# A change to a kernel

A Trainium2 kernel in raw Bass. Each change is traced through the code before it is run; then its result is given, and at the end why.

## The inputs

The reference program's inputs, by name, type and shape:

~~~text
x: float32 [16, 512, 256]
ctx_512: float32 [16, 1601, 128]
g_xattn: float32 [1]
g_ffn: float32 [1]
L0_xattn_Wk: float32 [256, 256]
L0_xattn_bk: float32 [256]
L0_xattn_Wq: float32 [256, 256]
L0_xattn_bq: float32 [256]
L0_xattn_Wv: float32 [256, 256]
L0_xattn_bv: float32 [256]
L0_xattn_Wck: float32 [128, 256]
L0_xattn_bck: float32 [256]
L0_xattn_Wcq: float32 [256, 256]
L0_xattn_bcq: float32 [256]
L0_xattn_Wcv: float32 [128, 256]
L0_xattn_bcv: float32 [256]
L0_xattn_Wp: float32 [256, 256]
L0_xattn_bp: float32 [256]
L0_ffn_Wg: float32 [256, 32]
L0_ffn_W1: float32 [32, 256, 128]
L0_ffn_W2: float32 [32, 128, 256]
L0_ffn_W3: float32 [32, 256, 128]
L0_ffn_Ws1: float32 [256, 256]
L0_ffn_Ws2: float32 [256, 256]
L0_ffn_Ws3: float32 [256, 256]
~~~

## The kernel

This version passes the check below. Parts that the changes do not touch are left out, as marked.

~~~python
from contextlib import ExitStack
import numpy as np
import concourse.bass as bass
from concourse import mybir
F32 = mybir.dt.float32
BF16 = mybir.dt.bfloat16
I32 = mybir.dt.int32
U32 = mybir.dt.uint32
ALU = mybir.AluOpType
ACT = mybir.ActivationFunctionType
AX = mybir.AxisListType
PARTS = "PFMLX"
class Event:
    def __init__(self, sem, by=1, **events):
        self.sem, self.by = sem, by
# ... lines 16 to 42 left out
    def wait_ge(self, ev, part, i, alone=False):
        key = (ev, part)
        if self.seen.get(key, -(10**9)) >= i:
            return
        self.seen[key] = i
        value = part.start(ev) + i * ev.by
        if isinstance(value, int) and value <= 0:
            return
        assert isinstance(value, int) or (ev.n["P"] + ev.n["F"] + i) > 0
        self.e.wait_ge(ev.sem, value)
        if (self.alone or alone) and not isinstance(value, int):
            self.e.sem_inc(self.spare, 1)
def limits(B):
    tokens = 512 * B
    pairs, E, GR = 4 * tokens, 32, 256
    cap = 4 * pairs // E
    stride = cap + GR
    groups = -(-((pairs + E * (GR - 1)) // GR) // 4) * 4
    dump = E * stride
    return tokens, cap, stride, groups, dump
ROW = 256 + 1 + 32
T, C, TC, CC, H, D = 512, 256, 1601, 128, 16, 16
NQ, KC = T // 128, C // 128
NCT = (TC + 127) // 128
REST = TC - 128 * (NCT - 1)
VE = D + 1
VW = 8 * VE
E, K = 32, 4
# ... lines 71 to 77 stand in the diff
    ch, r = divmod(n, SLOTS // 2)
    v, r = divmod(r, NCT + NQ)
    return (ch, v, "cross", r) if r < NCT else (ch, v, "self", r - NCT)
def shape_of(kind, kt):
    if kind == "cross":
        return (128 if kt < NCT - 1 else REST), 0, kt, T + 128 * kt
# ... lines 84 to 99 left out
ROUTE = ([("fetch",), ("soft_a",), ("soft_b",)] + [(f, k) for k in range(K) for f in ("choose_a", "choose_b")]
         + [("rank",), ("pick",), ("rows_a",), ("rows_b",)])
SCATTER = [("scatter", q, k) for q in range(NQ) for k in range(K)]
DEFERRED = ("split", "value", "shift", "outproj", "hidden", "shared")
def plan(kind):
    if kind == "P":
        return [[x] for x in [("trans", "ln1", kc) for kc in range(KC)] + split_items(0) + stack_items(0) + stack_items(1) + value_items(0)
# ... lines 107 to 114 stand in the diff
            out[at + n].append(it)
            load[at + n] += cost
    def fill(lo, hi, items, costs):
        level = (sum(costs) + sum(load[lo:hi])) / (hi - lo)
        i, due = 0, 0.0
        for n in range(lo, hi):
            due += level - load[n]
            while i < len(items) and (due >= costs[i] / 2 or n == hi - 1):
                out[n].append(items[i])
                due -= costs[i]
                i += 1
    fin, more = kind in "ML", kind in "FM"
    quad, early = HALF // 2, 6
    deal(0, (2, 3, 5, 7, 9), value_items(1), 1.35)
    deal(0, (12, 16, 20), stack_items(2), 0.0)
    deal(0, (50, 54, 58), stack_items(3), 0.0)
    if fin:
        deal(0, (8, 24, 28, 29, 30, 31, 37, 39, 40, 41), FINISH[:10], 0.9)
        deal(0, (43, 46), FINISH[10:12], 2.9)
        deal(0, (49, 50, 51, 52), FINISH[12:], 0.8)
    if more:
        deal(0, (42, 54, 47, 53, 55, 56), [("load_x",), ("load_ctx",), ("stats1",), ("norm1",)]
             + [("trans", "ln1", kc) for kc in range(KC)], 0.5)
        deal(0, (57, 60, 63, 66, 69, 72, 75), split_items(0), 1.8)
        deal(HALF, range(24, 41, 4), value_items(0), 1.35)
        deal(HALF, range(47, 66, 3), split_items(1), 1.8)
    if fin:
        deal(HALF, (9, 10, 11, 12, 13, 14, 15, 16, 17, 18, 19, 22, 23, 24, 25), ROUTE, 1.0)
        deal(HALF, range(28, 28 + len(SCATTER)), SCATTER, 0.0)
# ... lines 144 to 149 stand in the diff
    for q in range(1, 5 if more else 4):
        fill(at, quad * q - early, *max_items(q % 4))
        at = quad * q - early
        deal(at, (0, 1), [("whole", q % 4), ("shift", q % 4)], 0.3)
    return [sorted(here, key=lambda it: it[0] in DEFERRED) for here in out]
BANKS = {"trans": 1, "split": 1, "value": 1, "own": 1, "cross": 1, "rest": 1, "shift": 1, "outproj": 1, "router": 1,
         "hidden": 2, "shared": 1, "rank": 1, "spread": 2, "table": 1}
PLACES = (((0, 2), (11, 16)), ((2, 5), (16, 21)), ((5, 8), (21, 27)), ((8, 11), (27, 32)))
class Plan:
    def __init__(self, kind):
# ... lines 160 to 162 left out
        for here in self.items:
            for it in here:
                for i in range(BANKS.get(it[0], 0)):
                    self.bank[it, i], self.turn[it, i], self.number[it, i] = n % RB, self.uses[n % RB] + 1, n + 1
                    self.uses[n % RB] += 1
# ... lines 168 to 174 stand in the diff
    SCALE = 1.0 / float(np.sqrt(D))
    EPS = 1e-5
    with ExitStack() as ctx:
        def sb(name, shape, dt=F32):
            return ctx.enter_context(nc.sbuf_tensor(name, shape, dt))
# ... lines 180 to 186 left out
        wg = sb("wg", [128, KC, E])
# ... lines 188 to 198 left out
        QW, KW = 4 * 2 * T, 4 * (T + TC + 1)
        cut = lambda at, n: stacks[:, at:at + n].rearrange("p (h c) -> p h c", h=4)
# ... lines 201 to 203 left out
        SW = T + TC - 2 * 512 + 1
# ... lines 205 to 208 left out
        xt = sb("xt", [128, KC, T])
        ct = sb("ct", [128, TC])
        yg = sb("yg", [128, 2, T])
        oc = sb("oc", [128, 2, T])
        num = sb("num", [128, 2, T])
        den = sb("den", [128, 2, T])
# ... lines 215 to 220 left out
        lgt = sb("lgt", [128, NQ, E])
# ... lines 222 to 224 left out
        ps = ctx.enter_context(nc.psum_tensor("scores", [128, SB, 512], F32))
        pm = ctx.enter_context(nc.psum_tensor("ring", [128, RB, 512], F32))
        po = ctx.enter_context(nc.psum_tensor("outs", [128, 512], F32))
        xr = ct[:, 0:NQ * C].rearrange("p (q c) -> p q c", c=C)
        cnt = sb("cnt", [128, E])
        down = sb("down", [128, E])
# ... lines 231 to 237 stand in the diff
        xs = split[0][:, 0:2 * NQ * ROW].bitcast(F32)
        xs3 = xs.rearrange("p (q c) -> p q c", c=ROW)
        room = split[1][:, :].bitcast(F32)
        cuts = np.cumsum([0, K * NQ * E, K * NQ * E] + 3 * [NQ * E] + 4 * [K * NQ] + [3 * NQ, NQ * E // 2]).tolist()
        hot, pick, sm, eq, place, best, wt, rowf, ok, tot = (room[:, a:b] for a, b in zip(cuts[:10], cuts[1:11]))
        mem = room[:, cuts[10]:cuts[11]].bitcast(BF16)
# ... lines 244 to 256 stand in the diff
        spare_rows = dump + T * K
        v3 = lambda a: a.rearrange("p (q e) -> p q e", e=E)
        v4 = lambda a: a.rearrange("p (k f) -> p k f", k=K)
        by_q = lambda a: a.unsqueeze(2).broadcast_to([128, NQ, E])
        by_e = lambda a: a.unsqueeze(1).broadcast_to([128, NQ, E])
        def event(name, by=1, **n):
            return Event(ctx.enter_context(nc.semaphore(f"s_{name}")), by, **n)
# ... lines 264 to 267 left out
        ring = event("ring", **{k: p.entries for k, p in PLANS.items()})
# ... lines 269 to 279 left out
        guess = event("guess", P=1, F=1, M=2, L=1, X=1)
        ln1 = event("ln1", P=4, F=4, M=4)
        xn2 = event("xn2", M=4, L=4, X=4)
        inverse = event("inverse", **each(4))
        routed = event("routed", M=40, L=40, X=40)
# ... lines 285 to 294 stand in the diff
        mixed = event("mixed", **each(4))
        narrow = event("narrow", 16, **each(4))
        inv_out = event("inv_out", 16, **each(4))
        spread = event("spread", 16, **each(4))
        packed = event("packed", 4 * 16, **each(4))
        scattered = event("scattered", 16, M=16, L=16, X=16)
        loaded = event("loaded", 16, P=LOADS)
# ... lines 302 to 310 left out
        xn_out = event("xn_out", 16, M=1, L=1, X=1)
        x1_out = event("x1_out", 16, M=1, L=1, X=1)
# ... lines 313 to 319 stand in the diff
            ev.n["P"] = 1
        spare = {e: ctx.enter_context(nc.semaphore(f"spare_{e}")) for e in ("pe", "act", "dve", "pool", "sp")}
        def full(eng, part, it, i=0):
            eng.wait_ge(ring, part, PLANS[part.kind].number[it, i])
        def read(eng, part, it, i=0, **how):
            p = PLANS[part.kind]
            eng.wait_ge(freed[p.bank[it, i]], part, p.turn[it, i], **how)
        def bank_of(part, it, i=0):
            return PLANS[part.kind].bank[it, i]
        def free_of(part, it, i=0):
            return freed[bank_of(part, it, i)].sem
        def split_of(ch, kind):
            i, wt_, n0, n, at = {
                "cq": (2, wcq, 0, T, 0), "q": (0, wq, 0, T, T),
                "k": (1, wk, 0, T, 0), "ck0": (3, wck, 0, 512, T),
# ... lines 335 to 340 stand in the diff
        next_of = lambda part: 0 if part.kind == "P" else part.b + 1
        shift_no = lambda part, g: 1 if part.kind == "P" else g or 4
# ... lines 343 to 345 left out
        def pe_program(eng):
# ... lines 347 to 351 left out
            def scores(part, n, pair):
                ch, v, kind, kt = slot_of(n)
                m, q0, _, k0 = shape_of(kind, kt)
                qc = 0 if kind == "cross" else T
                g = 2 * ch + v
                for p in range(2):
# ... lines 358 to 362 left out
                    eng.matmul(ps[0:m, k, q0:T], kst[g][0:KR + 2, j, k0:k0 + m],
                               qst[g][0:KR + 2, j, qc + q0:qc + T], start=True, stop=True).then_inc(scored.sem, 1)
            def weighted(part, n):
                ch, v, kind, kt = slot_of(n % SLOTS)
                m, q0, vi, _ = shape_of(kind, kt)
# ... lines 368 to 380 left out
                for j in range(4):
                    hl = 4 * v + j
                    mm = eng.matmul(po[32 * j:32 * j + 32, q0:T], vt[ch][0:m, VW * vi + VE * hl:VW * vi + VE * hl + 32],
                                    prob[0:m, n % 2, j, q0:T], start=kt == 0, stop=last)
                    if j == 3:
                        mm.then_inc(summed.sem, 1)
            def item(part, it):
# ... lines 388 to 433 left out
                elif what == "cross":
# ... lines 435 to 437 left out
                    eng.matmul(dst, qst[g][0:KR, j, 128 * qt:128 * qt + 128],
                               kst[g][0:KR, j, T + 512 * of:T + 512 * of + 512], start=True, stop=True).then_inc(ring.sem, 1)
                elif what == "rest":
# ... lines 441 to 443 left out
                    for qt in range(NQ):
                        mm = eng.matmul(dst[:, 66 * qt:66 * qt + 66], qst[g][0:KR, j, 128 * qt:128 * qt + 128],
                                        kst[g][0:KR, j, T + TC - 66:T + TC], start=True, stop=True)
                        if qt == NQ - 1:
                            mm.then_inc(ring.sem, 1)
                elif what == "own":
# ... lines 450 to 453 left out
                    eng.matmul(dst[:, 0:n], qst[g][0:KR, j, T + 128 * qt:T + n], kst[g][0:KR, j, 0:n], start=True, stop=False)
# ... lines 455 to 468 left out
                elif what == "router":
# ... lines 470 to 472 left out
                    for q in range(NQ):
                        for kc in range(KC):
                            mm = eng.matmul(dst[:, E * q:E * q + E], xt[:, kc, 128 * q:128 * q + 128], wg[:, kc, :],
# ... lines 476 to 495 left out
                elif what == "spread":
                    for i in range(2):
                        dst = take(part, it, i)
                        pe.wait_ge(copied, part, 0)
# ... lines 500 to 506 stand in the diff
                    pe.wait_ge(routed, part, 30)
                    for q in range(NQ + 1):
                        for p in range(min(q, NQ - 1) + 1):
                            mm = eng.matmul(dst[:, E * q:E * q + E], (tri if p == q else ones)[:, :], mem[:, E * p:E * p + E],
# ... lines 511 to 525 left out
                    if n or not part.first:
                        weighted(part, n - 1)
            start = Part("P", 0, B - 2)
            pe.wait_ge(loaded, start, LOADS)
            pe.wait_ge(consts, start, CONSTS)
            pe.wait_ge(setup, start, 4)
            run(start)
            pe.wait_ge(oned, start, 8)
            run(Part("F", 0, B - 2))
            for b in range(1, B - 1):
                run(Part("M", b, B - 2))
            run(Part("L", B - 1, B - 2))
            left = Part("X", B - 1, B - 2)
            weighted(left, -1)
# ... lines 540 to 545 stand in the diff
                for p in range(2):
                    i, j = 4 * n + 2 * pair + p, 2 * pair + p
                    act.wait_ge(scored, part, i + 1)
                    act.wait_ge(summed, part, n - 1)
                    eng.activation(prob[0:m, n % 2, j, q0:T], ps[0:m, i % SB, q0:T], ACT.Exp, scale=SCALE).then_inc(exped.sem, 1)
# ... lines 551 to 617 left out
            act.wait_ge(consts, start, CONSTS)
            for g in range(4):
                flat = kst[g][KR:KR + 2, :, :].rearrange("p h c -> p (h c)")
                n = KW // 128 * 128
                eng.dma_start(flat[:, 0:n].rearrange("p (a c) -> p a c", c=128),
                              ones[0:2, :].unsqueeze(1).broadcast_to([2, n // 128, 128])).then_inc(oned.sem, 16)
                eng.dma_start(flat[:, n:KW], ones[0:2, 0:KW - n]).then_inc(oned.sem, 16)
            act.wait_ge(loaded, start, LOADS)
            eng.activation(gates[:, :], gates[:, :], ACT.Tanh).then_inc(gated.sem, 1)
            act.wait_ge(consts, start, CONSTS)
            act.wait_ge(setup, start, 4)
            run(start)
            run(Part("F", 0, B - 2))
            for b in range(1, B - 1):
                run(Part("M", b, B - 2))
            run(Part("L", B - 1, B - 2))
            left = Part("X", B - 1, B - 2)
            outs(left, -1)
            run(left)
        def dve_program(eng):
            dve = Engine(eng, spare["dve"])
            def row_stats(part, src, which):
# ... lines 640 to 646 left out
                eng.tensor_scalar(var[:, :], mv[:, :, 1], EPS, None, ALU.add).then_inc(ln.sem, 1)
                dve.wait_ge(ln, part, at + 9)
                dve.wait_ge(newton, part, 16 * (stats_no(part, which) - 1))
                eng.tensor_scalar(rstd[:, :].bitcast(I32), var[:, :].bitcast(I32), -0.5, float(0x5F3759DF), ALU.mult, ALU.add
# ... lines 651 to 662 left out
            def tables(part):
                done = [0]
                def then(op):
                    op.then_inc(tabled.sem, 1)
                    done[0] += 1
# ... lines 668 to 677 stand in the diff
                a, o, n = gend, gtmp, 1
                while n < E:
                    then(eng.tensor_tensor(o[:, n:E], a[:, n:E], a[:, 0:E - n], ALU.add))
                    then(eng.tensor_copy(o[:, 0:n], a[:, 0:n]))
                    a, o, n = o, a, 2 * n
                last = a[:, E - 1:E]
                then(eng.tensor_scalar(gcl, gid, 1.0, last, ALU.add, ALU.min))
                then(eng.tensor_scalar(gcl, gcl, -1.0, None, ALU.add))
                then(eng.tensor_tensor(le, per(a), bc(gcl), ALU.is_le))
                then(eng.tensor_tensor(les, le, per(a), ALU.mult))
                then(eng.tensor_reduce(tab[:, 0, :], le, AX.X, ALU.add))
                then(eng.tensor_reduce(tmp[:, 0, :], les, AX.X, ALU.max))
                then(eng.tensor_tensor(tmp[:, 0, :], gcl, tmp[:, 0, :], ALU.subtract))
                then(eng.tensor_scalar(tmp[:, 0, :], tmp[:, 0, :], 256.0, None, ALU.mult))
                then(eng.tensor_scalar(tmp[:, 1, :], tab[:, 0, :], float(stride), None, ALU.mult))
                then(eng.tensor_tensor(tab[:, 1, :], tmp[:, 0, :], tmp[:, 1, :], ALU.add))
                then(eng.tensor_scalar(tmp[:, 0, :], gid, last, None, ALU.is_ge))
                then(eng.tensor_scalar(tmp[:, 1, :], tab[:, 1, :], -1.0, float(spare_rows), ALU.mult, ALU.add))
                then(eng.tensor_tensor(tmp[:, 1, :], tmp[:, 1, :], tmp[:, 0, :], ALU.mult))
                then(eng.tensor_tensor(tab[:, 1, :], tab[:, 1, :], tmp[:, 1, :], ALU.add))
            def item(part, it):
# ... lines 699 to 724 left out
                elif what == "router":
                    full(dve, part, it)
                    eng.tensor_copy(lgt[:, :, :], pm[:, bank_of(part, it), 0:E * NQ].rearrange("p (q e) -> p q e", e=E)
# ... lines 728 to 736 left out
                elif what == "soft_b":
                    dve.wait_ge(soft, part, 1)
                    step(part, 3, lambda: eng.tensor_reduce(tot[:, NQ:2 * NQ], v3(sm), AX.X, ALU.add))
# ... lines 740 to 743 left out
                    eng.tensor_scalar(xs3[:, :, C:C + 1], token[:, :].unsqueeze(2), float(T * fin_of(part)), None, ALU.add
# ... lines 745 to 763 left out
                elif what == "spread":
# ... lines 765 to 770 left out
                    dve.wait_ge(spread, part, -1)
                    eng.tensor_tensor(num[:, :, :], num[:, :, :], den[:, :, :], ALU.mult).then_inc(mixed.sem, 1)
                    dve.wait_ge(mixed, part, -1)
                    eng.tensor_tensor(yg[:, 1, :], num[:, 0, :], num[:, 1, :], ALU.add).then_inc(mixed.sem, 1)
                elif what == "table":
                    tables(part)
                    full(dve, part, it)
                    eng.tensor_copy(tabt[0:2 * NC2, :], pm[0:2 * NC2, bank_of(part, it), 0:128]).then_inc(free_of(part, it), 1)
                elif what == "rank":
# ... lines 780 to 783 left out
                    eng.tensor_tensor(cnt[:, :], cnt[:, :], src[:, E * NQ:E * NQ + E], ALU.add).then_inc(free_of(part, it), 1)
# ... lines 785 to 798 left out
            def second(part, it):
                what = it[0]
                if what == "split":
# ... lines 802 to 806 left out
                    eng.scalar_tensor_tensor(out=rest[:, no % 2, 0:n], in0=pm[:, bank_of(part, it), 0:n], scalar=bcol[:, i, ch:ch + 1],
                                             in1=first, op0=ALU.add, op1=ALU.subtract).then_inc(free_of(part, it), 1)
# ... lines 809 to 814 left out
                elif what == "value":
# ... lines 816 to 821 left out
                    for i in range(nk):
                        op = eng.tensor_tensor(
                            vt[ch][0:n, VW * (k0 + i):VW * (k0 + i + 1)].rearrange("p (h e) -> p h e", e=VE)[:, :, 0:D],
                            src[:, 128 * i:128 * i + 128].rearrange("p (h d) -> p h d", d=D),
                            (bvb if k0 >= NCT else bcvb)[0:n, cs].rearrange("p (h d) -> p h d", d=D), ALU.add)
                        if i == nk - 1:
                            op.then_inc(free_of(part, it), 1)
                elif what == "outproj":
# ... lines 830 to 832 left out
                    eng.scalar_tensor_tensor(out=xr[:, q, :], in0=pm[:, bank_of(part, it), 0:C], scalar=gates[:, 0:1], in1=xr[:, q, :],
                                             op0=ALU.mult, op1=ALU.add).then_inc(free_of(part, it), 1)
# ... lines 835 to 838 left out
                elif what == "hidden":
# ... lines 840 to 842 left out
                    eng.scalar_tensor_tensor(out=sig_g[:, 1, :], in0=sig_g[:, 0, :], scalar=1.0, in1=pm[:, bank_of(part, it), :],
                                             op0=ALU.add, op1=ALU.mult).then_inc(free_of(part, it), 1)
# ... lines 845 to 848 left out
                elif what == "shared":
# ... lines 850 to 853 left out
                    eng.scalar_tensor_tensor(out=xr[:, q, :], in0=pm[:, bank_of(part, it), 0:C], scalar=gates[:, 1:2], in1=xr[:, q, :],
                                             op0=ALU.mult, op1=ALU.add).then_inc(free_of(part, it), 1)
# ... lines 856 to 874 left out
            start = Part("P", 0, B - 2)
            item(start, ("stats1",))
            item(start, ("norm1",))
            for c in range(2):
                eng.memset(vt[c][:, :], 1.0).then_inc(setup.sem, 1)
            eng.memset(table[:, :], 0).then_inc(setup.sem, 1)
            dve.wait_ge(loaded, start, LOADS)
            dve.wait_ge(gated, start, 1)
            eng.tensor_scalar(bpt[:, :], bpt[:, :], gates[:, 0:1], None, ALU.mult).then_inc(setup.sem, 1)
            dve.wait_ge(setup, start, 4)
            dve.wait_ge(consts, start, CONSTS)
            run(start)
            run(Part("F", 0, B - 2))
            for b in range(1, B - 1):
                run(Part("M", b, B - 2))
            run(Part("L", B - 1, B - 2))
            run(Part("X", B - 1, B - 2))
        def pool_program(eng):
            pool = Engine(eng, spare["pool"], alone=True)
            def inverse_root(part, which):
                at = 16 * (stats_no(part, which) - 1)
                pool.wait_ge(guess, part, stats_no(part, which))
                for i in range(4):
# ... lines 898 to 902 left out
                    eng.tensor_scalar(newt[:, :], newt[:, :], -0.5, 1.5, ALU.mult, ALU.add).then_inc(newton.sem, 1)
                    pool.wait_ge(newton, part, at + 4 * i + 3)
                    eng.tensor_tensor(rstd[:, :], rstd[:, :], newt[:, :], ALU.mult).then_inc(newton.sem, 1)
            def mask(part, n):
                ch, v, kind, kt = slot_of(n)
                if kind == "self":
                    q0 = 128 * kt
                    pool.wait_ge(exped, part, 4 * n + 4)
                    eng.affine_select(out=prob[:, n % 2, :, q0:q0 + 128], in_=prob[:, n % 2, :, q0:q0 + 128],
                                      compare_op=ALU.is_ge, fill=0.0, base=0, pattern=[[0, 4], [1, 128]],
                                      channel_multiplier=-1).then_inc(masked.sem, 1)
            def sums(part, n):
# ... lines 915 to 919 left out
                if part.kind != "X":
                    pool.wait_ge(inv_out, part, g)
                    eng.dma_start(dsum[:, :], bass.AP(oc[:, :, :].tensor, D * 2 * T, [[32 * 2 * T, 4], [32, 32], [1, 32]])
# ... lines 923 to 926 left out
            def inverses_out(part, g):
                pool.wait_ge(inverse, part, g + 1)
                pool.wait_ge(spread, part, g)
                eng.dma_start(scr["inverses"].rearrange("j (r c) -> (j r) c", c=32), dsum[:, :]).then_inc(inv_out.sem, 16)
            def inverses_in(part, g):
# ... lines 932 to 934 left out
                eng.dma_start(den[64 * v:64 * v + 64, :, :].rearrange("p a n -> p (a n)"),
                              scr["inverses"].unsqueeze(1).broadcast_to([4, D, 2 * T])).then_inc(spread.sem, 16)
            def divide(part, g):
                pool.wait_ge(packed, part, g + 1)
                pool.wait_ge(spread, part, g + 1)
# ... lines 940 to 943 left out
                eng.tensor_tensor(yg[:, g % 4 // 2, :], num[:, 0, :], num[:, 1, :], ALU.add).then_inc(mixed.sem, 1)
# ... lines 945 to 947 left out
            def item(part, it):
# ... lines 949 to 951 left out
                elif what == "bias":
                    pool.wait_ge(xr_in, part, 1)
                    for q in range(NQ):
                        eng.tensor_tensor(xr[:, q, :], xr[:, q, :], bpt[:, :], ALU.add).then_inc(biased.sem, 1)
                elif what == "scatter":
                    q, k = it[1:]
# ... lines 958 to 963 stand in the diff
            def second(part, it):
                what = it[0]
# ... lines 966 to 1004 left out
            eng.memset(ident[:, :], 0.0).then_inc(consts.sem, 1)
            eng.memset(maskb[:, :], 0.0).then_inc(consts.sem, 1)
            pool.wait_ge(consts, start, 2)
            eng.affine_select(out=ident[:, :], in_=ident[:, :], compare_op=ALU.not_equal, fill=1.0, base=0,
                              pattern=[[-1, 128]], channel_multiplier=1).then_inc(consts.sem, 1)
            eng.affine_select(out=maskb[:, :], in_=maskb[:, :], compare_op=ALU.is_ge, fill=-1e30, base=0,
                              pattern=[[-1, 128]], channel_multiplier=1).then_inc(consts.sem, 1)
            pool.wait_ge(consts, start, 3)
            eng.tensor_copy(identb[:, :], ident[:, :]).then_inc(consts.sem, 1)
            eng.memset(tri[:, :], 1.0).then_inc(consts.sem, 1)
            pool.wait_ge(consts, start, 6)
            eng.affine_select(out=tri[:, :], in_=tri[:, :], compare_op=ALU.is_gt, fill=0.0, base=0,
                              pattern=[[1, 128]], channel_multiplier=-1).then_inc(consts.sem, 1)
            eng.memset(ones[:, :], 1.0).then_inc(consts.sem, 1)
            eng.memset(cnt[:, :], 0.0).then_inc(consts.sem, 1)
            eng.iota(down[:, :], pattern=[[-1, E]], base=E, channel_multiplier=0,
                     allow_small_or_imprecise_dtypes=True).then_inc(consts.sem, 1)
            eng.iota(over[:, :], pattern=[[128, K * NQ]], base=dump, channel_multiplier=1,
# ... lines 1023 to 1029 stand in the diff
            pool.wait_ge(consts, start, CONSTS)
            pool.wait_ge(loaded, start, LOADS)
            pool.wait_ge(setup, start, 4)
            run(start)
            run(Part("F", 0, B - 2))
            for b in range(1, B - 1):
                run(Part("M", b, B - 2))
            run(Part("L", B - 1, B - 2))
            left = Part("X", B - 1, B - 2)
# ... lines 1039 to 1050 stand in the diff
            def item(part, it):
                what = it[0]
                if what == "load_x":
                    if part.fin:
                        full(sp, part, ("trans", "xn2", KC - 1))
                        sp.wait_ge(xn_out, part, 1)
                    else:
                        sp.wait_ge(ring, part, 0)
                    eng.dma_start(xa[:, :, :], x[next_of(part)].rearrange("(q p) c -> p q c", p=128)).then_inc(x_in.sem, 16)
                elif what == "load_ctx":
                    if part.kind != "P":
                        full(sp, part, value_items(1)[3])
                    if part.fin:
                        sp.wait_ge(x1_out, part, 1)
                    eng.dma_start(ct[:, :], ctx_t[next_of(part)][:, 0:TC]).then_inc(ctx_in.sem, 16)
                elif what == "stack":
                    g, kind = it[1:]
                    ch, v = divmod(g, 2)
                    dst, parts, done, c0 = {"q": (qst, QP, stacked, 0), "ck0": (kst, KP, stacked, 0),
                                            "ck3": (kst, KP, stacked_rest, 2 * T)}[kind]
                    cn = cut_cols[kind]
                    if part.kind != "P":
                        sp.wait_ge(scored, part, 4 * (NCT + NQ) * (g + 1) if ch == 0 else 0)
                    i = 1 if kind == "ck0" else 0
                    sp.wait_ge(wrote[i], part, 0 if ch else 2 if kind == "ck3" else 1)
                    for r, src in enumerate(parts):
                        eng.dma_start(dst[g][D * r:D * r + D, :, c0:c0 + cn],
                                      scr["parts"][ch, PIECES.index(kind), src][64 * v:64 * v + 64, 0:cn].rearrange(
                                          "(h d) c -> d h c", d=D)).then_inc(done[g].sem, 16)
                elif what == "xr":
                    if part.kind == "X":
                        sp.wait_ge(ring, part, 0)
                    else:
                        full(sp, part, value_items(1)[3])
                    sp.wait_ge(x1_out, part, 0)
                    eng.dma_start(xr[:, :, :], x[fin_of(part)].rearrange("(q p) c -> p q c", p=128)).then_inc(xr_in.sem, 16)
                elif what == "norm2":
                    sp.wait_ge(xn2, part, 4)
                    eng.dma_start(tiles(scr["xn"], fin_of(part)), xa[:, :, :]).then_inc(xn_out.sem, 16)
                elif what == "fetch":
                    sp.wait_ge(xn_out, part, 1)
                    for i in range(2):
                        sp.wait_ge(wrote[i], part, (2 - i) if part.more else 0)
                    if part.kind == "X":
                        sp.wait_ge(scattered, part, 0)
                    else:
                        full(sp, part, ("shared", NQ - 1))
                    eng.dma_start(xs3[:, :, 0:C], tiles(scr["xn"], fin_of(part))).then_inc(xs_in.sem, 16)
                elif what == "experts":
                    i = it[1]
                    sp.wait_ge(scored, part, 4 * (NCT + NQ) * (i + 1) if part.kind == "L" else 0)
                    for lo, hi in PLACES[i]:
                        at = 0
                        for name in ("W1", "W3"):
                            for kc in range(KC):
                                n = w[name].shape[2]
                                eng.dma_start(wall[:, lo:hi, at:at + n], w[name][lo:hi, 128 * kc:128 * kc + 128, :].rearrange(
                                    "e p c -> p e c")).then_inc(walled.sem, 16)
                                at += n
# ... lines 1110 to 1135 stand in the diff
                    ch, kind = it[1], it[2]
                    i, wt_, n0, n, at, piece, no = split_of(ch, kind)
                    cn = cut_cols[kind]
                    sp.wait_ge(low, part, no + 1)
                    if part.kind != "P":
                        for g in range(2 * ch, 2 * ch + 2):
                            sp.wait_ge((stacked_rest if kind == "ck3" else stacked)[g], part, ch)
                    eng.dma_start(scr["parts"][ch, PIECES.index(kind)][:, :, 0:cn].rearrange("k p c -> p k c"),
                                  split[piece % 2][:, :].rearrange("p (k c) -> p k c", k=3)[:, :, 0:cn]
                                  ).then_inc(wrote[piece % 2].sem, 16)
                elif what == "shift":
                    g = it[1]
                    read(sp, part, it)
                    if part.kind != "P":
                        sp.wait_ge(scored, part, 4 * (NCT + NQ) if g == 0 else 0)
# ... lines 1151 to 1153 left out
                elif what == "shared" and it[1] == NQ - 1:
                    for q in range(NQ):
                        read(sp, part, ("shared", q))
                    eng.dma_start(tiles(scr["sums0"], fin_of(part)), xr[:, :, :]).then_inc(x1_out.sem, 16)
# ... lines 1158 to 1189 left out
            sp.wait_ge(loaded, start, LOADS)
            sp.wait_ge(consts, start, CONSTS)
            run(start)
            run(Part("F", 0, B - 2))
            for b in range(1, B - 1):
                run(Part("M", b, B - 2))
            run(Part("L", B - 1, B - 2))
# ... lines 1197 to 1203 stand in the diff
        block.scalar(act_program)
        block.vector(dve_program)
        block.gpsimd(pool_program)
        block.sync(sp_program)
def build_experts(nc, B, scr, wall, table):
    E, C, H, KC, GR = 32, 256, 128, 2, 256
    tokens, cap, stride, groups, dump = limits(B)
    spare_rows = dump + T * K
    U, UW, UO = 8, 4, 4
    turns = groups // U
    with ExitStack() as ctx:
        def sb(name, shape, dt=F32):
            return ctx.enter_context(nc.sbuf_tensor(name, shape, dt))
        we = [sb(f"e_we{i}", [128, 2 * KC * H + C]) for i in range(UW)]
        ident = sb("e_ident", [128, 128])
        xin = [sb(f"e_xin{i}", [128, 2, ROW]) for i in range(U)]
        tok = [sb(f"e_tok{i}", [128, 2], I32) for i in range(U)]
# ... lines 1221 to 1226 left out
        NT = -(-groups // 128) * 128 + 4
        pt = [ctx.enter_context(nc.psum_tensor(f"e_pt{i}", [128, KC, GR], F32)) for i in range(2)]
        phd = [ctx.enter_context(nc.psum_tensor(f"e_ph{i}", [128, 2, GR], F32)) for i in range(2)]
        py = [ctx.enter_context(nc.psum_tensor(f"e_py{i}", [128, 2, C], F32)) for i in range(2)]
        def event(name, by=1, **n):
            return Event(ctx.enter_context(nc.semaphore(f"e_{name}")), by, **n)
        four = dict(F=U, M=U, X=U)
        consts = event("consts", F=2)
# ... lines 1235 to 1247 left out
        spare = {e: ctx.enter_context(nc.semaphore(f"e_spare_{e}")) for e in ("pe", "act", "dve", "pool", "sp")}
# ... lines 1249 to 1253 left out
        def pe_program(eng):
# ... lines 1255 to 1283 left out
            def run(part):
                if part.first:
                    pe.wait_ge(consts, part, 2)
# ... lines 1287 to 1296 left out
        def act_program(eng):
            act_ = Engine(eng, spare["act"])
            held = {}
# ... lines 1300 to 1304 left out
            def weights(part, g):
# ... lines 1306 to 1311 left out
                eng.copy(we[g % UW][:, :], wall[:, bass.ds(e, 1), :].rearrange("p o c -> p (o c)")).then_inc(we_done.sem, 1)
                act_.wait_ge(xin_in[g % U], part, g // U + 1)
                act_.wait_ge(evicted, part, g - (U - 1))
                eng.copy(wcol[g % U][:, :].unsqueeze(2), xin[g % U][:, :, bass.ds(e + (C + 1), 1)]).then_inc(weighed.sem, 1)
# ... lines 1316 to 1332 left out
        def dve_program(eng):
            dve = Engine(eng, spare["dve"])
            def silu(part, g):
# ... lines 1336 to 1338 left out
                eng.scalar_tensor_tensor(out=sl[i][:, :], in0=th[i][:, :], scalar=1.0, in1=phd[i][:, 0, :],
                                         op0=ALU.add, op1=ALU.mult).then_inc(silued.sem, 1)
# ... lines 1341 to 1344 left out
            def name(part, g):
# ... lines 1346 to 1348 left out
                eng.tensor_copy(tok[u][:, :].unsqueeze(2), xin[u][:, :, C:C + 1]).then_inc(named.sem, 1)
# ... lines 1350 to 1367 left out
        def pool_program(eng):
            eng.memset(ident[:, :], 0.0).then_inc(consts.sem, 1)
            eng.wait_ge(consts.sem, 1)
            eng.affine_select(out=ident[:, :], in_=ident[:, :], compare_op=ALU.not_equal, fill=1.0, base=0,
                              pattern=[[-1, 128]], channel_multiplier=1).then_inc(consts.sem, 1)
            pool = Engine(eng, spare["pool"], alone=True)
            def add(part, g):
# ... lines 1375 to 1378 left out
                for q in range(2):
                    eng.indirect_dma_start(
                        scr[f"sums{i}"], bass.IndirectOffsetOnAxis(ap=tok[u][:, q:q + 1].bitcast(U32), axis=0),
                        yo[g % UO][:, q, :], None, compute_op=ALU.add).then_inc(added[i].sem, 16)
# ... lines 1383 to 1386 left out
        def sp_program(eng):
            sp = Engine(eng, spare["sp"], alone=True)
            held = {}
            def load(part, g):
                u = g % U
                for ev in (turned, named, weighed):
                    sp.wait_ge(ev, part, g - (U - 1))
                if u % 4 == 0:
                    _, held["row"] = nc.values_load_multi_w_load_instructions(
                        table[0:1, bass.ds(U * part.b + g + NT, 4)], engines=[mybir.EngineType.SP], min_val=0, max_val=spare_rows)
                eng.dma_start(xin[u][:, :, :], scr["slots"][bass.ds(held["row"][u % 4], GR), :].rearrange("(q p) c -> p q c", p=128)
                              ).then_inc(xin_in[u].sem, 16)
            def run(part):
# ... lines 1400 to 1405 left out
                else:
                    for i in range(2):
                        sp.wait_ge(added[i], part, U // 2)
            parts(eng, run)
        block = ctx.enter_context(nc.Block())
# ... lines 1411 to 1415 left out
def build_merge(nc, B, scr, out):
    with ExitStack() as ctx:
        both = [ctx.enter_context(nc.sbuf_tensor(f"m_sums{i}", [128, B, NQ, C], F32)) for i in range(2)]
        come = [[ctx.enter_context(nc.semaphore(f"m_come{i}_{b}")) for b in range(B)] for i in range(2)]
        added = ctx.enter_context(nc.semaphore("m_added"))
        gone = ctx.enter_context(nc.semaphore("m_gone"))
        rows = lambda dram, b: dram[b * T:(b + 1) * T, :].rearrange("(p q) c -> p q c", q=NQ)
        def dve_program(eng):
            for b in range(B):
                for i in range(2):
                    eng.wait_ge(come[i][b], 16)
                eng.tensor_tensor(both[0][:, b, :, :], both[0][:, b, :, :], both[1][:, b, :, :], ALU.add).then_inc(added, 1)
        def act_program(eng):
            for b in range(B):
                eng.dma_start(both[1][:, b, :, :], rows(scr["sums1"], b)).then_inc(come[1][b], 16)
        def sp_program(eng):
            for b in range(B):
                eng.dma_start(both[0][:, b, :, :], rows(scr["sums0"], b)).then_inc(come[0][b], 16)
            for b in range(B):
                eng.wait_ge(added, b + 1)
                eng.dma_start(rows(out, b), both[0][:, b, :, :]).then_inc(gone, 16)
            eng.wait_ge(gone, 16 * B)
        block = ctx.enter_context(nc.Block())
# ... lines 1439 to 1441 left out
def build(nc, arrays, out):
    x, ctx_t = arrays["x"], arrays["ctx_t"]
    B, T, C = x.shape
    w = {k.split("_")[-1]: a for k, a in arrays.items() if k.startswith("L0_")}
    w["g_xattn"], w["g_ffn"] = arrays["g_xattn"], arrays["g_ffn"]
    E = w["Wg"].shape[1]
    tokens, cap, stride, groups, dump = limits(B)
    def dram(name, shape, dt=F32):
        return nc.dram_tensor(f"scratch_{name}", shape, dt, kind="Internal").ap()
    scr = {
        "sums0": dram("sums0", [B * T + 256, C]),
        "sums1": dram("sums1", [B * T + 256, C]),
        "xn": dram("xn", [B * T, C]),
        "inverses": dram("inverses", [4, 2 * T]),
        "parts": dram("parts", [2, 3, 3, 128, 1090], BF16),
        "slots": dram("slots", [dump + 128 * 16 + 256, ROW]),
    }
    with ExitStack() as ctx:
# ... lines 1460 to 1467 stand in the diff
    import concourse.bacc as bacc
    from concourse.bass_utils import run_bass_kernel_spmd
    nc = bacc.Bacc("TRN2", target_bir_lowering=False, num_devices=1)
    data, args = {}, {}
    for name, value in inputs.items():
        value = np.asarray(value)
        if name == "ctx_512":
            name, value = "ctx_t", value.transpose(0, 2, 1)
        data[f"in_{name}_dram"] = np.ascontiguousarray(value)
# ... lines 1477 to 1483 left out
~~~

## The check

Each version is built for the chip and then run in the instruction-level simulator with its race detector on. The run must end, and the outputs must be finite and agree with the reference within bounds. A version can fail by a data race, a semaphore race, a deadlock, NaN or inf, wrong values, a read of memory that it has not written, or a refusal by the build. The simulator fills memory that was never written with NaN and refuses most reads of bytes that still belong to an earlier tile.

## Change 1, to the kernel above

~~~diff
--- before.py
+++ after.py
@@ -71,7 +71,7 @@
 SLOTS = 2 * 2 * (NCT + NQ)
 HALF = SLOTS
 RB, SB = 4, 3
-LOADS, CONSTS = 9 + 2 + 4 + 3 + 2, 14
+LOADS, CONSTS = 9 + 2 + 4 + 3 + 2, 15
 KINDS = ("cq", "q", "k", "ck0", "ck1", "ck2", "ck3")
 PIECES = ("q", "ck0", "ck3")
 def slot_of(n):
@@ -107,8 +107,7 @@
                 + max_items(0)[0] + [("whole", 0), ("shift", 0)] + split_items(1)]
     if kind == "X":
         f = FINISH
-        return [[x] for x in f[:2] + [("spread",), ("experts", 3)] + f[2:10] + ROUTE + [("table",), ("fill", 0)] + f[10:]
-                + [("fill", 1)] + SCATTER]
+        return [[x] for x in f[:2] + [("spread",), ("experts", 3)] + f[2:10] + ROUTE + [("table",)] + f[10:] + SCATTER]
     out, load = [[] for _ in range(2 * HALF)], [0.0] * (2 * HALF)
     def deal(at, places, items, cost):
         for n, it in zip(places, items, strict=True):
@@ -144,6 +143,7 @@
     if kind == "L":
         deal(0, (36, 70, 104), [("experts", i) for i in range(3)], 0.0)
     if more:
+        deal(0, range(1, 4 * E, 4), [("blank", e) for e in range(E)], 0.0)
         deal(0, (84, 88, 92), stack_items(0), 0.0)
         deal(0, (118, 122, 126), stack_items(1), 0.0)
     at = 0
@@ -168,7 +168,7 @@
                     n += 1
         self.entries = n
 PLANS = {kind: Plan(kind) for kind in PARTS}
-def build_attention(nc, B, x, ctx_t, w, scr, stacks, wall, table):
+def build_attention(nc, B, x, ctx_t, w, scr, stacks, wall, keep, table):
     tokens, cap, stride, groups, dump = limits(B)
     QP, KP = (0, 0, 1, 1, 0, 2), (0, 1, 0, 1, 2, 0)
     KR = D * len(QP)
@@ -231,7 +231,6 @@
         over = sb("over", [128, K * NQ])
         rows = sb("rows", [128, K * NQ], I32)
         token = sb("token", [128, NQ])
-        zero = sb("zero", [128, C])
         sel = sb("sel", [128, 64])
         tri = sb("tri", [128, 128], BF16)
         ones = sb("ones", [128, 128], BF16)
@@ -244,13 +243,13 @@
         act_t, sig_t = (s[:, 0:4 * T].bitcast(F32).rearrange("p (m n) -> p m n", m=2) for s in split)
         NC2 = -(-groups // 128)
         NT = NC2 * 128 + 4
+        blank = keep[:, 0:2 * ROW].rearrange("p (q c) -> p q c", c=ROW)
         late = prob[:, :, :, :].rearrange("p a h n -> p (a h n)")
-        ends = np.cumsum([0, 2 * T, 2 * T, 2 * ROW, E, E, E, E, E, E, NC2, NC2, NC2 * E, NC2 * E, 2 * NC2, 2 * NC2, 128]).tolist()
-        act_x, sig_x, blank, ncap, firstz, gend, gtmp, gint, zrow, gid, gcl, le, les, tab, tmp, tabt = (
+        ends = np.cumsum([0, 2 * T, 2 * T, E, E, E, E, NC2, NC2, NC2 * E, NC2 * E, 2 * NC2, 2 * NC2, 128]).tolist()
+        act_x, sig_x, ncap, gend, gtmp, gint, gid, gcl, le, les, tab, tmp, tabt = (
             late[:, a:b] for a, b in zip(ends[:-1], ends[1:]))
         act_x, sig_x = (s.rearrange("p (m n) -> p m n", m=2) for s in (act_x, sig_x))
-        blank = blank.rearrange("p (q c) -> p q c", c=ROW)
-        gint, zrow, tabt = (s.bitcast(I32) for s in (gint, zrow, tabt))
+        gint, tabt = (s.bitcast(I32) for s in (gint, tabt))
         le, les = (s.rearrange("p (c e) -> p c e", e=E) for s in (le, les))
         tab, tmp = (s.rearrange("p (k c) -> p k c", c=NC2) for s in (tab, tmp))
         gates_of = lambda part: (act_x, sig_x) if part.kind == "X" else (act_t, sig_t)
@@ -285,10 +284,10 @@
         tagged = event("tagged", M=2, L=2, X=2)
         setup = event("setup", P=4)
         oned = event("oned", 16, P=8)
-        tabled = event("tabled", X=29)
+        tabled = event("tabled", X=28)
         consts = event("consts", P=CONSTS)
         masked = event("masked", **each(16))
-        blanked = event("blanked", X=4)
+        numbered = event("numbered", X=1)
         low = event("low", P=14, F=14, M=14)
         newton = event("newton", P=16, F=16, M=32, L=16, X=16)
         biased = event("biased", M=4, L=4, X=4)
@@ -313,7 +312,7 @@
         xs_in = event("xs_in", 16, M=1, L=1, X=1)
         zeroed = event("zeroed", 16, M=1, L=1, X=1)
         walled = event("walled", 16, L=30, X=10)
-        filled = event("filled", 16, X=E + 1)
+        filled = ctx.enter_context(nc.semaphore("s_filled"))
         tab_in = event("tab_in", 16, X=2 * NC2)
         primed = [tanhed, soft, xn2, routed, biased, xr_in, xn_out, x1_out, xs_in]
         for ev in primed:
@@ -335,6 +334,8 @@
                 "ck1": (3, wck, 512, 512, 0), "ck2": (3, wck, 1024, 512, 512), "ck3": (3, wck, 1536, TC - 1536, 1024)}[kind]
             piece = 3 * ch + {"cq": 0, "q": 0, "k": 1, "ck0": 1}.get(kind, 2)
             return i, wt_, n0, n, at, piece, 7 * ch + KINDS.index(kind)
+        def cleared(batches):
+            return 2 * 16 * E * min(batches, cap // T)
         cut_cols = {"q": 2 * T, "ck0": 2 * T, "ck3": T + TC - 2 * T}
         tiles = lambda dram, b: dram[bass.ds(b * T, T), :].rearrange("(q p) c -> p q c", p=128)
         fin_of = lambda part: part.b if part.kind == "X" else part.b - 1
@@ -500,7 +501,7 @@
                         eng.matmul(dst[64:128, :], sel[:, :], oc[:, i, :], start=True, stop=True).then_inc(ring.sem, 1)
                 elif what == "table":
                     dst = take(part, it)
-                    pe.wait_ge(tabled, part, 29)
+                    pe.wait_ge(tabled, part, 28)
                     eng.transpose(dst[0:2 * NC2, 0:128], tab.rearrange("p k c -> p (k c)"), ident[:, :]).then_inc(ring.sem, 1)
                 elif what == "rank":
                     dst = take(part, it)
@@ -540,6 +541,7 @@
             run(left)
         def act_program(eng):
             act = Engine(eng, spare["act"])
+            held = {}
             def exps(part, n, pair):
                 ch, v, kind, kt = slot_of(n)
                 m, q0, _, _ = shape_of(kind, kt)
@@ -668,10 +670,9 @@
                     dve.wait_ge(tabled, part, done[0])
                 bc = lambda v: v.unsqueeze(2).broadcast_to([128, NC2, E])
                 per = lambda v: v.unsqueeze(1).broadcast_to([128, NC2, E])
-                dve.wait_ge(blanked, part, 4)
+                dve.wait_ge(numbered, part, 1)
                 read(dve, part, ("rank",))
                 then(eng.tensor_scalar(ncap, cnt[:, :], float(cap), None, ALU.min))
-                then(eng.tensor_tensor(zrow, ncap, firstz, ALU.add))
                 then(eng.tensor_scalar(gint, ncap, 255.0, None, ALU.add))
                 then(eng.tensor_scalar(gint, gint, 8, None, ALU.arith_shift_right))
                 then(eng.tensor_copy(gend, gint))
@@ -958,6 +959,8 @@
                     pool.wait_ge(routed, part, 40)
                     pool.wait_ge(xs_in, part, 1)
                     pool.wait_ge(tagged, part, 2)
+                    if q == k == 0:
+                        eng.wait_ge(filled, cleared(fin_of(part) + 1))
                     eng.indirect_dma_start(
                         scr["slots"], bass.IndirectOffsetOnAxis(ap=rows[:, NQ * k + q:NQ * k + q + 1].bitcast(U32), axis=0),
                         xs[:, ROW * q:ROW * q + ROW], None).then_inc(scattered.sem, 16)
@@ -1023,7 +1026,9 @@
                      allow_small_or_imprecise_dtypes=True).then_inc(consts.sem, 1)
             eng.iota(token[:, :], pattern=[[128, NQ]], base=0, channel_multiplier=1,
                      allow_small_or_imprecise_dtypes=True).then_inc(consts.sem, 1)
-            eng.memset(zero[:, :], 0.0).then_inc(consts.sem, 1)
+            eng.memset(blank[:, :, 0:C], 0.0).then_inc(consts.sem, 1)
+            eng.iota(blank[:, :, C:], pattern=[[128, 2], [0, 1 + E]], base=tokens, channel_multiplier=1,
+                     allow_small_or_imprecise_dtypes=True).then_inc(consts.sem, 1)
             eng.tensor_copy(sel[:, :].rearrange("p (j d) -> p j d", d=D),
                             ident[:, :].rearrange("p (j c) -> p j c", c=32)[:, :, D:D + 1].broadcast_to([128, 4, D])
                             ).then_inc(consts.sem, 1)
@@ -1039,12 +1044,7 @@
             sums(left, -1)
             pool.wait_ge(summed, left, 0)
             eng.iota(gid, pattern=[[128, NC2]], base=0, channel_multiplier=1,
-                     allow_small_or_imprecise_dtypes=True).then_inc(blanked.sem, 1)
-            eng.iota(firstz, pattern=[[stride, E]], base=0, channel_multiplier=0,
-                     allow_small_or_imprecise_dtypes=True).then_inc(blanked.sem, 1)
-            eng.memset(blank[:, :, 0:C], 0.0).then_inc(blanked.sem, 1)
-            eng.iota(blank[:, :, C:], pattern=[[128, 2], [0, 1 + E]], base=tokens, channel_multiplier=1,
-                     allow_small_or_imprecise_dtypes=True).then_inc(blanked.sem, 1)
+                     allow_small_or_imprecise_dtypes=True).then_inc(numbered.sem, 1)
             run(left)
         def sp_program(eng):
             sp = Engine(eng, spare["sp"], alone=True)
@@ -1110,26 +1110,22 @@
                         eng.dma_start(wall[:, lo:hi, at:at + C], w["W2"][lo:hi].rearrange("e p c -> p e c")).then_inc(walled.sem, 16)
                 elif what == "table":
                     read(sp, part, it)
+                    eng.wait_ge(filled, cleared(B) + 16 * E + 16)
                     for k in range(2):
                         for c in range(NC2):
                             at = (1, NT)[k] + 128 * c
                             eng.dma_start(table[0:1, at:at + 128], tabt[NC2 * k + c:NC2 * k + c + 1, :]).then_inc(tab_in.sem, 16)
-                elif what == "fill":
-                    half = it[1]
-                    sp.wait_ge(tabled, part, 2)
-                    sp.wait_ge(blanked, part, 4)
-                    for e in range(E // 2 * half, E // 2 * (half + 1)):
-                        if e % 8 == 0:
-                            _, ends_at = nc.values_load_multi_w_load_instructions(
-                                zrow[0:1, e:e + 8], engines=[mybir.EngineType.SP], min_val=0, max_val=dump - 1)
-                        fill(scr["slots"][bass.ds(ends_at[e % 8], 256), :])
-                    if half:
-                        fill(scr["slots"][spare_rows:spare_rows + 256, :])
+                elif what == "blank" and part.b <= cap // T:
+                    at = it[1] * stride + T * part.b
+                    for h in range(2 if part.b < cap // T else 1):
+                        eng.dma_start(scr["slots"][at + 256 * h:at + 256 * h + 256, :].rearrange("(q p) c -> p q c", p=128),
+                                      blank[:, :, :]).then_inc(filled, 16)
+                    if part.b == cap // T and it[1] == E - 1:
+                        eng.dma_start(scr["slots"][spare_rows:spare_rows + 256, :].rearrange("(q p) c -> p q c", p=128),
+                                      blank[:, :, :]).then_inc(filled, 16)
                 elif what == "rows_b":
-                    eng.dma_start(tiles(scr["sums1"], fin_of(part)), zero[:, :].unsqueeze(1).broadcast_to([128, NQ, C])
+                    eng.dma_start(tiles(scr["sums1"], fin_of(part)), blank[:, 0, 0:C].unsqueeze(1).broadcast_to([128, NQ, C])
                                   ).then_inc(zeroed.sem, 16)
-            def fill(rows):
-                eng.dma_start(rows.rearrange("(q p) c -> p q c", p=128), blank[:, :, :]).then_inc(filled.sem, 16)
             def second(part, it):
                 what = it[0]
                 if what == "split" and it[2] in PIECES:
@@ -1197,7 +1193,7 @@
             left = Part("X", B - 1, B - 2)
             run(left)
             for ev, n in ((x1_out, 1), (xn_out, 1), (zeroed, 1), (scattered, 16), (walled, 10),
-                          (filled, E + 1), (tab_in, 2 * NC2)):
+                          (tab_in, 2 * NC2)):
                 sp.wait_ge(ev, left, n)
         block = ctx.enter_context(nc.Block())
         block.tensor(pe_program)
@@ -1460,8 +1456,10 @@
         TC, W = ctx_t.shape[2], 4 * 128 + C
         stacks = ctx.enter_context(nc.sbuf_tensor("stacks", [128, 2 * 8 * (3 * T + TC + 1)], BF16))
         wall = stacks[:, 0:2 * E * W].bitcast(F32).rearrange("p (e n) -> p e n", e=E)
-        table = ctx.enter_context(nc.sbuf_tensor("table", [1, 2 * (-(-groups // 128) * 128 + 4)], I32))
-        build_attention(nc, B, x, ctx_t, w, scr, stacks, wall, table)
+        entries = 2 * (-(-groups // 128) * 128 + 4)
+        keep = ctx.enter_context(nc.sbuf_tensor("keep", [128, max(2 * ROW, C + entries)], F32))
+        table = keep[0:1, C:C + entries].bitcast(I32)
+        build_attention(nc, B, x, ctx_t, w, scr, stacks, wall, keep, table)
         build_experts(nc, B, scr, wall, table)
     build_merge(nc, B, scr, out)
 def kernel(**inputs):
~~~

### Trace

**Step 1. The diff, hunk by hunk.**
- CONSTS goes from 14 to 15.
- Plan "X" drops the two "fill" items. The F and M plans gain 32 "blank" items at slots 1, 5, ..., 125.
- `build_attention` takes `keep`. The `zero` buffer goes, and `blank` becomes `keep[:, 0:2*ROW]`.
- The `late` carving loses blank, firstz and zrow.
- `tabled` goes from 29 to 28. `blanked` (4) becomes `numbered` (1). `filled` becomes a raw semaphore.
- `cleared(batches)` is added, along with an unused `held` on ACT.
- `tables` waits on `numbered` and drops the zrow op.
- The first scatter of a part waits on `filled`.
- The Pool preamble drops the zero memset and gains a memset and an iota of `blank`. Its tail keeps only the gid iota.
- SP "table" waits on `filled`. "blank" DMAs replace "fill". "rows_b" reads zeros from `blank[:, 0, 0:C]`. The final `filled` wait is gone.
- `build` allocates `keep`, and `table` becomes `keep[0:1, C:C+entries]`.

**Step 2. Counts.** Consts loses one increment (the zero memset) and gains two, so 14+1 = 15.
In `tables`, ncap, gint, shift and gend make 4. The loop n = 1, 2, 4, 8, 16 adds 10, the two gcl ops bring it to 16, and le through the last tab add make 12 more, giving 28. Both the `tabled` event and the PE wait say 28.
`numbered` has one increment and the wait asks for 1. The counts agree.

**Step 3. Coverage of the slots.** cap = 4·(4·512·B)/32 = 256B, stride = cap+256, and cap//T = B/2 for even B.
Part b writes rows e·stride+512b to +511 for b < B/2. Part b = B/2 writes the last 256 rows of each expert and, at e = 31, the spare rows.
With B = 8, b = 0..3 cover rows 0..2047 and b = 4 covers 2048..2303, which is the full stride of 2304. F and M reach b = B-2 = 6, so part 4 exists.
The total is 32·32·4 + 16·32 + 16, equal to `cleared(B) + 16*E + 16`. The SP wait in "table" can therefore be met, and only by all the blanks. The coverage question closes for an even B of at least 4.

**Step 4. Placement.** `range(1, 4*E, 4)` yields 32 places, the last being 125, below 2·HALF = 136, so the strict zip holds. "blank" has no entry in BANKS, so ring numbering is unchanged.

**Step 5. Bytes of `keep`.** ROW = 289, so `blank` covers columns 0..577 on all 128 partitions. Its q = 0 row is columns 0..288 and its q = 1 row is 289..577.
For B = 8, groups = 96, so entries = 2·(128+4) = 264 and `table` is columns 256..519 of partition 0.
The two views share columns 256..519 on partition 0. For any B, entries is at least 264, so the overlap exists.
Late use looks deliberate: SP writes `table` by DMA only after the total `filled` wait, so every blank DMA has finished reading. "rows_b" reads columns 0..255, outside `table`. The X-part reuse closes on `eng.wait_ge(filled, cleared(B) + 16 * E + 16)`.

**Step 6. Who else writes those bytes?** The DVE preamble still contains `eng.memset(table[:, :], 0).then_inc(setup.sem, 1)`, and no hunk removes or moves it. `table` used to be a buffer of its own. The memset now writes keep[0, 256..519].
The Pool preamble now writes `eng.memset(blank[:, :, 0:C], 0.0)`, columns 0..255 and 289..544, and `eng.iota(blank[:, :, C:], ...)`, columns 256..288 and 545..577. On partition 0 the memset meets `table` at 289..519 and the iota meets it at 256..288.

Does anything order Pool against DVE here?
- From the ident memset on, Pool's waits in front of these writes are `consts` 2, 3 and 6, all its own increments. `pool.wait_ge(setup, start, 4)` comes after them.
- DVE runs stats1, norm1, the vt memsets and then the table memset. Its `consts` wait comes after `setup`, so after the memset.
- norm1 needs Pool's Newton steps. Pool's printed preamble from the ident memset to `run(start)` holds none, and `run(start)` lies behind `setup` 4, so they must sit in the left-out lines before the ident memset. That orders DVE's memset after those steps but not after the later blank writes.

The engines run their own streams and synchronize only through semaphores, per the Trainium skill's architecture page. The two writes are unordered in the printed code.

**Step 7. Values under either order.** If Pool's iota lands last, table[0] holds 512B rather than 0. The table DMAs start at column 1 and at NT, so entry 0 is never rewritten.
If DVE lands last, the blank row at partition 0, q = 0 carries token 0 instead of 512B, with x still zero. Bytes 256..288 differ between the two orders, so this is a true write-write conflict.

**Step 8. The mid-stream `filled` wait.** In part M with b, the first scatter sits at slot HALF+28 = 96 and waits for `cleared(b)` = 1024·min(b, cap//T).
SP has no wait between part b-1's blanks and part b's. By slot 96 about 24 experts of part b, 48 DMAs, can be in flight on the same semaphore.
With b = 1, the wait of 1024 is meant for F's 64 DMAs, yet part 1's increments go to the same semaphore. The DMA page states that completion is not FIFO per issuing engine and warns about DMAs in flight sharing one semaphore. Whether a late blank could then overwrite a scattered row is not settled here.
It is taken as a possible second fault, of kind C, met in part M.

**Step 9. Remaining places.** Scatter rows of batch f lie below 512(f+1) in each expert, or in the dump area from `dump`. Part b = f+1 blanks lie at 512b and above, so those regions are disjoint.
`table` is now an AP with the same [1, entries] shape and int32 dtype, so its slices stay legal. SBUF grows by little: +2312 B for keep, less 1024 for zero and 1056 for table.
The bodies of lines 966 to 1004 are not shown.

**Step 10. Weighing.** One fault stands, and one is suspected. The unordered writes of keep[0, 256..519] by DVE and Pool are in the preamble, are present on every schedule, and are met before any blank DMA. The shared `filled` count is met only from part M on. The forecast is a data race on `keep`, with the semaphore race as the runner-up.

Verdict before the run: it fails with a data race (chance of passing: 6 in 100).

### Result

The version failed with a data race.

~~~text
RaceCondition: Single-core race (core 0)
WRITE(keep) without proper synchronization with prior op WRITE(keep) which is DVE instruction #17, but this WRITE is only synchronized with DVE instructions through #10.
Prior Instruction I-38248 : DVE Memset out=[dt.int32@keep_set+256:[[776, 1], [1, 520]]] mode=Const constant=0  update:S[s_setup]++1
Current Instruction I-52049 :  PL Memset out=[dt.float32@keep_set:[[776, 128], [289, 2], [1, 256]]] mode=Const constant=0  update:S[s_consts]++1
~~~

## Trying a fix

Step 6 found it: DVE #17, `keep_set+256` with 520 columns, is the `table` memset; the Pool write, synchronized through DVE #10, is the `blank` memset. Zeroing must follow all blank reads and precede SP's table DMAs. Step 8's suspected `filled` fault gets a wait too.

~~~diff
--- before.py
+++ after.py
@@ -283,7 +283,7 @@
         routed = event("routed", M=40, L=40, X=40)
         tagged = event("tagged", M=2, L=2, X=2)
-        setup = event("setup", P=4)
+        setup = event("setup", P=3)
         oned = event("oned", 16, P=8)
-        tabled = event("tabled", X=28)
+        tabled = event("tabled", X=29)
         consts = event("consts", P=CONSTS)
         masked = event("masked", **each(16))
@@ -502,5 +502,5 @@
                 elif what == "table":
                     dst = take(part, it)
-                    pe.wait_ge(tabled, part, 28)
+                    pe.wait_ge(tabled, part, 29)
                     eng.transpose(dst[0:2 * NC2, 0:128], tab.rearrange("p k c -> p (k c)"), ident[:, :]).then_inc(ring.sem, 1)
                 elif what == "rank":
@@ -530,5 +530,5 @@
             pe.wait_ge(loaded, start, LOADS)
             pe.wait_ge(consts, start, CONSTS)
-            pe.wait_ge(setup, start, 4)
+            pe.wait_ge(setup, start, 3)
             run(start)
             pe.wait_ge(oned, start, 8)
@@ -628,5 +628,5 @@
             eng.activation(gates[:, :], gates[:, :], ACT.Tanh).then_inc(gated.sem, 1)
             act.wait_ge(consts, start, CONSTS)
-            act.wait_ge(setup, start, 4)
+            act.wait_ge(setup, start, 3)
             run(start)
             run(Part("F", 0, B - 2))
@@ -673,4 +673,6 @@
                 dve.wait_ge(numbered, part, 1)
                 read(dve, part, ("rank",))
+                eng.wait_ge(filled, cleared(B) + 16 * E + 16)
+                then(eng.memset(table[:, :], 0))
                 then(eng.tensor_scalar(ncap, cnt[:, :], float(cap), None, ALU.min))
                 then(eng.tensor_scalar(gint, ncap, 255.0, None, ALU.add))
@@ -879,9 +881,8 @@
             for c in range(2):
                 eng.memset(vt[c][:, :], 1.0).then_inc(setup.sem, 1)
-            eng.memset(table[:, :], 0).then_inc(setup.sem, 1)
             dve.wait_ge(loaded, start, LOADS)
             dve.wait_ge(gated, start, 1)
             eng.tensor_scalar(bpt[:, :], bpt[:, :], gates[:, 0:1], None, ALU.mult).then_inc(setup.sem, 1)
-            dve.wait_ge(setup, start, 4)
+            dve.wait_ge(setup, start, 3)
             dve.wait_ge(consts, start, CONSTS)
             run(start)
@@ -1035,5 +1036,5 @@
             pool.wait_ge(consts, start, CONSTS)
             pool.wait_ge(loaded, start, LOADS)
-            pool.wait_ge(setup, start, 4)
+            pool.wait_ge(setup, start, 3)
             run(start)
             run(Part("F", 0, B - 2))
@@ -1117,4 +1118,6 @@
                             eng.dma_start(table[0:1, at:at + 128], tabt[NC2 * k + c:NC2 * k + c + 1, :]).then_inc(tab_in.sem, 16)
                 elif what == "blank" and part.b <= cap // T:
+                    if it[1] == 0 and part.b:
+                        eng.wait_ge(filled, cleared(part.b))
                     at = it[1] * stride + T * part.b
                     for h in range(2 if part.b < cap // T else 1):
~~~

DVE zeroes `table` only after every blank DMA has counted, and SP's table DMAs follow through the freed bank. `setup` falls to 3, `tabled` rises to 29, and `keep` does not grow. SP's wait on `cleared(part.b)` puts each part's increments after the preceding parts' ones, so the scatter's count is unambiguous. The risks are a left-out wait for `setup` 4, which would deadlock, and a further fault in left-out lines; passing is more likely than not. Chance of passing: 77 in 100.

The patched version passed the check.

The run confirms that the moved `table` memset stops this race; the patched version was not run on a chip. It cures the fault. SP's wait on `cleared(part.b)` was not tested alone, so step 8's fault is not proven; it gives up overlap between parts' blanks. "Zeroing must follow all blank reads" holds only for reads of the shared columns: "rows_b" reads columns 0..255 and none of them.

## Why change 1 failed

The rule that decides the case is the architecture page's: engines are ordered only by semaphores. Before the change `table` was a tensor of its own, so its early memset needed no order against Pool. A chip has the race too. The reported pair writes zeros both times, but the following iota on `blank[:, :, C:]` is equally unordered, so entry 0 of `table` or the blank token numbers depend on timing (not run).

The trace in hindsight. The forecast was right; step 6 decided it by noticing that the old memset now hits `blank`'s bytes. It guessed at left-out Newton lines.

Step 6's "The memset now writes keep[0, 256..519]" carries over step 5's example of B = 8, as do steps 7 and 10. The message's 520 entries make it 256 to 775, so `groups` is 129 to 256 and the overlap is 256 to 577. Step 7's "Bytes 256..288 differ" means columns and omits 545 to 577. Its "table[0] holds 512B" is also inexact: the iota writes float32 into `keep` and `table` is bitcast to int32, so the entry would be that number's float32 bit pattern.

Step 9's "+2312 B for keep, less 1024 for zero and 1056 for table" is really 3104 - 1024 - 2080 = 0.

Step 8's "SP has no wait between part b-1's blanks and part b's" is false: the `split` items wait on `low`; none printed waits on `filled`.

Step 8's doubt left out that Pool waits on `xs_in` before `filled`, and that SP issues that DMA after the earlier parts' blanks. Uncounted increments are safe when ordered after the wait or after the counted increments. The first run stopped at the preamble race, and the patched version adds a wait there, so neither run judged the count without it.

To carry over. When a buffer becomes a view of another, list every read and write under both names, the old preamble memsets included, and find what orders each pair on the shared bytes in which at least one side writes.
